# A change to a kernel

A Trainium2 kernel in raw Bass. Each change is traced through the code before it is run; then its result is given, and at the end why.

## The inputs

The reference program's inputs, by name, type and shape:

~~~text
x: float32 [3125, 32]
src: int32 [50000]
dst: int32 [50000]
edge_attr_3: float32 [50000, 3]
edge_weight: float32 [50000]
node_vec: float32 [3125]
L1_gnn_alpha1: float32 [1]
L1_gnn_alpha2: float32 [1]
L1_gnn_alpha3: float32 [1]
L1_gnn_alpha4: float32 [1]
L2_gnn_conv_w: float32 [3, 8, 32, 32]
L2_gnn_conv_b: float32 [3, 8, 32]
L2_gnn_wc: float32 [3, 3, 32]
L2_gnn_bg: float32 [3, 4, 32]
L3_gnn_stn1_w: float32 [125, 1, 64]
L3_gnn_stn1_b: float32 [64]
L3_gnn_stn2_w: float32 [125, 64, 64]
L3_gnn_stn2_b: float32 [64]
L3_gnn_stn3_w: float32 [64, 64]
L3_gnn_stn3_b: float32 [64]
L3_gnn_stn4_w: float32 [64, 3]
L3_gnn_stn4_b: float32 [3]
L3_gnn_conv_w: float32 [125, 32, 32]
L3_gnn_conv_b: float32 [32]
~~~

## The kernel

This version passes the check below. Parts that the changes do not touch are left out, as marked.

~~~python
from contextlib import ExitStack
import numpy as np
import concourse.bass as bass
from concourse import mybir
ALU = mybir.AluOpType
ACT = mybir.ActivationFunctionType
AX = mybir.AxisListType
F32 = mybir.dt.float32
F16 = mybir.dt.float16
BF16 = mybir.dt.bfloat16
I32 = mybir.dt.int32
P = 128
D = 32
SPLITS = 3
EPS = 1e-5
ITERS = 4
KS = 5
CELLS = KS - 1
NODE_ROWS = CELLS * CELLS * KS
def gnn_kernel(nc, x, src, dst, edge_attr, edge_weight, node_vec, alpha1, alpha2, alpha3, alpha4,
               conv_w, conv_b, wc, bg, stn1_w, stn1_b, stn2_w, stn2_b, stn3_w, stn3_b, stn4_w,
               stn4_b, sconv_w, sconv_b, out):
    N = x.shape[0]
    E = src.shape[0]
    LAYERS = conv_w.shape[0]
    H = stn2_w.shape[1]
    NP = 125
    NJ = N // NP
    assert NP * NJ == N and H == 2 * D
    U = 8
    B = U // 2
# ... lines 32 to 35 left out
    BANK = 512
    CHUNKS = [(c, min(BANK, N - c)) for c in range(0, N, BANK)]
    M = SPLITS * D + 1
    NOH = 4
    G = -(-(E + P * NJ) // (P * U)) * U
    GTURNS = G // U
# ... lines 42 to 48 stand in the diff
    ROUNDS = 1 + ITERS
# ... lines 50 to 55 stand in the diff
            return ctx.enter_context(nc.sbuf_tensor(name, shape, dt))
        def sem(name):
            return ctx.enter_context(nc.semaphore(name))
        tab_feat = nc.dram_tensor("tab_feat", (N, D), F32).ap()
        tab_t = nc.dram_tensor("tab_t", (N, 4), F32).ap()
        tab_z = [nc.dram_tensor(f"tab_z_{n}", (N * NODE_ROWS, 4 * c), F32).ap() for n, c in enumerate((H, D))]
        adj = nc.dram_tensor("adj", (NJ, NP, N), F32).ap()
        rows_dram = nc.dram_tensor("rows_dram", (P * G + T, PC), F32).ap()
        PS = ctx.enter_context(nc.psum_tensor("PS", [P, 8 * BANK], F32))
# ... lines 65 to 69 left out
        pay = sb("pay", [P, G, PC])
        basis = sb("basis", [P, G, 8])
        row2 = sb("row2", [P, 2, G], I32)
        dstg = sb("dstg", [P, G])
        block_of = sb("block_of", [1, G], I32)
        first_of = sb("first_of", [1, NJ + 1], I32)
        iota16 = sb("iota16", [P, N + 1], F16)
        iota_q = sb("iota_q", [P, NP])
# ... lines 78 to 81 left out
        fold = sb("fold", [M, D + 1])
# ... lines 83 to 89 stand in the diff
        oh = arena[:, 0:NOH * OHW].bitcast(BF16).rearrange("p (s n) -> p s n", s=NOH)
# ... lines 91 to 103 stand in the diff
        HC0 = HB0 + 2 * B * KS * KS
# ... lines 105 to 111 stand in the diff
        parts = sb("parts", [P, U, M + 1], BF16)
        pslot = sb("pslot", [P, 2, B, PC])
        slots = sb("slots", [P, 2, 2, B], I32)
# ... lines 115 to 118 left out
        accA = acc[0:NP, 0:N]
        pay0 = acc[:, 0:PC * T].rearrange("p (t c) -> p t c", c=PC)
        pos_i = sb("pos_i", [P, T], I32)
        xs, hs, cur = (sb(n, [NP, NJ, D]) for n in ("xs", "hs", "cur"))
# ... lines 123 to 141 stand in the diff
        gate_b = sb("gate_b", [NP, LAYERS, 3, D])
# ... lines 143 to 147 left out
        b1, b2, b3 = sb("b1", [NP, H]), sb("b2", [NP, H]), sb("b3", [NP, H])
        b4, bc = sb("b4", [NP, 3]), sb("bc", [NP, D])
        def tmp(width, at):
            return arena[0:NP, at:at + NJ * width].rearrange("p (j d) -> p j d", j=NJ)
        tmpA, tmpB = tmp(H, 0), tmp(H, NJ * H)
# ... lines 153 to 157 left out
        loaded_z = sem("loaded_z")
# ... lines 159 to 164 left out
        blocks_ready = sem("blocks_ready")
# ... lines 166 to 174 left out
        hat_sum = sem("hat_sum")
        gmsg_ready, gmsg_done = sem("gmsg_ready"), sem("gmsg_done")
# ... lines 177 to 180 left out
        gsum_done = sem("gsum_done")
# ... lines 182 to 186 left out
        table_built, table_stored = sem("table_built"), sem("table_stored")
        rows_ready = sem("rows_ready")
        edges_ready = sem("edges_ready")
        gathered = [sem(f"gathered{b}") for b in range(2)]
        raw_free = sem("raw_free")
        dve_loop = sem("dve_loop")
# ... lines 193 to 198 left out
        agg_copied = sem("agg_copied")
# ... lines 200 to 203 left out
        z_mm = sem("z_mm")
        z_dve, z_act = sem("z_dve"), sem("z_act")
        z_stored = [sem(f"z_stored{h}") for h in range(2)]
# ... lines 207 to 209 left out
        def gate(eng, name, s, value):
            eng.wait_ge(s, value)
# ... lines 212 to 219 stand in the diff
        n_rows = n_landed = n_raw = 0
        per_batch = {s: 16 * B * (2 if s[0] == "grouped" else 1) for s in GATHERS}
        for s in GATHERS:
            order[s], landed0[s], raw0[s] = n_rows, n_landed, n_raw
# ... lines 224 to 232 left out
        def _(sp):
            for h in range(2):
                sp.sem_inc(z_stored[h], 32)
            sp.sem_inc(a_stored, 32)
# ... lines 237 to 247 left out
            sp.dma_start(xs[:], node_rows(x)).then_inc(loaded, 16)
# ... lines 249 to 252 left out
            sp.dma_start(grouped_dram, pay[:].rearrange("p g c -> p (g c)")).then_inc(holes_stored, 16)
# ... lines 254 to 263 left out
            sp.dma_start(w4[:], stn4_w).then_inc(loaded_w, 16)
# ... lines 265 to 275 stand in the diff
                    for n in range(RING):
                        sp.wait_ge(a_used, k * NJ + RING * i + n + 1)
                        for p0, p1 in ((0, 112), (112, NP)):
# ... lines 279 to 303 stand in the diff
            sp.wait_ge(out_stored, 16)
# ... lines 305 to 366 left out
        def _(pe):
# ... lines 368 to 389 left out
            def transposes(view, width):
                n_tr[0] += 1
                pe.wait_ge(tr_ready, n_tr[0])
                for j in range(NJ):
                    c = BANK * (j // 4) + NP * (j % 4)
                    mm = pe.transpose(PS[0:width, c:c + NP], view[:, j, :], ident[0:NP, 0:NP])
                mm.then_inc(tr_done, 1)
            def products(lhs, rhs, cout, per_bank):
                n_mm[0] += 1
                pe.wait_ge(mm_ready, n_mm[0])
                for j in range(NJ):
                    c = BANK * (j // per_bank) + cout * (j % per_bank)
                    mm = pe.matmul(PS[0:NP, c:c + cout], lhs[:, NP * j:NP * j + NP], rhs,
                                   start=True, stop=True)
# ... lines 404 to 410 stand in the diff
                with pe.Fori(0, TURNS) as i:
                    for b in range(2):
                        pe.wait_ge(parts_ready, 2 * TURNS * k + 2 * i + b + 1)
                        for u in range(b * B, b * B + B):
                            pe.wait_ge(onehot_ready, t0 + U * i + u + 1)
                            for c, w in CHUNKS:
                                mm = pe.matmul(PS[0:M, c:c + w], parts[:, u, 0:M], oh[:, u % NOH, c:c + w],
                                               start=False, stop=False, skip_group_check=True)
                            mm.then_inc(tile_done, 1)
                for c, w in CHUNKS:
                    mm = pe.matmul(PS[0:M, c:c + w], zeros_l[:, 0:M], iota16[:, c:c + w], start=False, stop=True)
                mm.then_inc(sum_done, 1)
                pe.wait_ge(sum_copied, 2 * (ROUNDS + k + 1))
# ... lines 424 to 426 left out
                mm.then_inc(fold_done, 1)
            def adjacency():
                pe.sem_inc(ahot_used, 2)
                pe.wait_ge(blocks_ready, 1)
                pe.wait_ge(agg_copied, 1)
                with pe.Fori(0, NJ) as j:
# ... lines 433 to 437 left out
                    with pe.Fori(g0, g1) as g:
                        pe.wait_ge(ahot_ready, g + 1)
                        for c, w in CHUNKS:
                            mm = pe.matmul(PS[0:NP, c:c + w], srch2[:, bass.ds((g % 2) * P, NP)],
                                           oh2[:, bass.ds((g % 2) * 2 * OHW + c, w)],
                                           start=False, stop=True, skip_group_check=True)
                        mm.then_inc(ahot_used, 1)
# ... lines 445 to 451 stand in the diff
                        pe.wait_ge(a_loaded[n], 32 * (k * (NJ // RING) + i) + 32)
                        for m, c, w in DPARTS:
                            o = PS[D * (m % 4):D * (m % 4) + D, (m // 4) * BANK:(m // 4) * BANK + w]
# ... lines 455 to 461 stand in the diff
                    c = BANK * (j // 12) + 40 * (j % 12)
                    mm = pe.transpose(PS[0:NP, c:c + D], acc[0:D, j:N:NJ], ident[0:D, 0:D])
                mm.then_inc(fold_done, 1)
            def group_of(turn):
# ... lines 466 to 479 stand in the diff
                        pe.wait_ge(hat_ready, 2 * i + b + 1)
                        for u in range(B):
# ... lines 482 to 501 stand in the diff
                    c = (2 + 4 * (q % 2)) * BANK + u * P
                    mm = pe.transpose(PS[0:NP, c:c + P], grq[:, q % 2, u, :], ident[:, :])
                mm.then_inc(hot_turned, 1)
            def source_offsets(i, q):
                group = nc.values_load_multi_w_load_instructions(
                    block_of[0:1, bass.ds(B * i + B * q, B)], engines=(mybir.EngineType.PE,), min_val=0,
                    max_val=NJ - 1)[1]
                pe.wait_ge(hot_copied, i + q + 1)
                for u in range(B):
                    c = (3 + 4 * (q % 2)) * BANK + 4 * u
                    mm = pe.matmul(PS[:, c:c + 4], hotT[:, q % 2, u * P:(u + 1) * P],
                                   t4f[:, bass.ds(group[u] * 4, 4)], start=True, stop=True)
                mm.then_inc(tsrc_ready, 1)
            def build(n):
                width = (H, D)[n]
                pe.wait_ge(loaded_z, 16 * (n + 1))
                wz = wbuf if n == 0 else \
                    wbuf[0:D].rearrange("i k o -> i (k o)")[:, 0:KS ** 3 * D].rearrange("i (k o) -> i k o", o=D)
                per = BANK // width
                with pe.Fori(0, NJ) as j:
                    pe.wait_ge(z_in, NJ * n + j + 1)
                    for plane in range(KS):
                        if plane >= 1:
                            pe.wait_ge(z_dve, CELLS * (NJ * n + j) + max(plane - 1, 0) + 1)
                        if plane != 1:
                            pe.wait_ge(z_act, CELLS * (NJ * n + j) + max(plane - 2, 0) + 1)
                        for k0 in range(0, KS * KS, per):
                            k1 = min(k0 + per, KS * KS)
                            c = (plane % 2) * ZBANKS * BANK + k0 * width
                            mm = pe.matmul(PS[0:NP, c:c + (k1 - k0) * width], hcur[0:width, :],
                                           wz[0:width, plane * KS * KS + k0:plane * KS * KS + k1, :],
                                           start=True, stop=True)
                        mm.then_inc(z_mm, 1)
                        if n == 1 and plane >= 1:
                            source_offsets(SIDE * j, plane - 1)
                        if n == 1 and plane < SIDE:
                            turn_sources(SIDE * j, plane)
                if n == 1:
                    for q in range(SIDE * NJ, 2 * GTURNS):
                        turn_sources(0, q)
                        source_offsets(0, q)
            for stage in STAGES:
# ... lines 544 to 552 left out
                elif stage[0] == "hats":
                    hat_sums()
                    transposes(hsum[:, :, 0:KS ** 3], KS ** 3)
# ... lines 556 to 569 stand in the diff
        @block.scalar
        def _(act):
            n_ax = [0]
            def unary(pairs):
                n_ax[0] += 1
                act.wait_ge(ax_ready, n_ax[0])
                for out_, in_, f in pairs:
                    ins = nc.scalar.activation(out_, in_, f)
                ins.then_inc(ax_done, 1)
            def root(n):
                act.wait_ge(var_ready, n)
                nc.scalar.activation(st[:, 1, :], st[:, 0, :], ACT.Sqrt).then_inc(std_ready, 1)
            def set_rows(stage):
                if stage[0] == "pass":
                    rows = [src_i]
                else:
                    rows = [row2[:, 0, :], row2[:, 1, :]]
                with act.Fori(0, turns_of[stage]) as i:
                    for b in range(2):
                        gate(act, "act", raw_free, raw0[stage] + 2 * i + b + 1)
# ... lines 590 to 595 stand in the diff
            def offset_rows(i, q):
                gate(act, "act", raw_free, raw0[("offsets", 1)] + i + q + 1)
                nc.scalar.copy(slots[:, q % 2, 0, :],
                               row2[:, 0, bass.ds(B * i + B * q, B)]).then_inc(rows_ready, 1)
            def hot_back(i, q):
                act.wait_ge(hot_turned, i + q + 1)
                c = (2 + 4 * (q % 2)) * BANK
                nc.scalar.copy(hotT[:, q % 2], PS[0:NP, c:c + BANK]).then_inc(hot_copied, 1)
            def build(n):
                width = (H, D)[n]
                if n == 1:
                    offset_rows(0, 0)
                with act.Fori(0, NJ) as j:
                    for plane in range(1, KS):
                        if n == 1:
                            hot_back(SIDE * j, plane - 1)
                            offset_rows(SIDE * j, plane)
                        act.wait_ge(z_mm, KS * (NJ * n + j) + plane + 2)
                        act.wait_ge(z_dve, CELLS * (NJ * n + j) + plane + 1)
                        for d2 in range(2):
                            cp = nc.scalar.copy(*corner(plane, plane - 1, 1, d2, width))
                        cp.then_inc(z_act, 1)
                if n == 1:
                    for q in range(SIDE * NJ, 2 * GTURNS):
                        hot_back(0, q)
                        if q + 1 < 2 * GTURNS:
                            offset_rows(0, q + 1)
            act.sem_inc(z_act, 1)
            act.wait_ge(pay_ready, 1)
            def hand_edges(i, first):
                for b in range(2):
# ... lines 627 to 630 left out
                    nc.scalar.copy(slots[:, b, 0, :], pos_i[:, at]).then_inc(pslot_ready, 1)
# ... lines 632 to 636 left out
            act.wait_ge(edges_ready, 1)
            root(1)
            unary([(st[:, 7:9, :], st[:, 5:7, :], ACT.Sqrt)])
            for stage in STAGES:
                if stage[0] == "adj":
                    with act.Fori(0, NJ) as j:
                        act.wait_ge(a_sum, j + 1)
                        act.wait_ge(a_stored, 32 * j + 32)
# ... lines 645 to 662 stand in the diff
                    copy_sums(k)
                    unary([(g3[:, :, 0, :], g3[:, :, 0, :], ACT.Sigmoid), (g3[:, :, 1, :], g3[:, :, 1, :], ACT.Tanh)])
                    unary([(g3[:, :, 2, :], g3[:, :, 2, :], ACT.Sigmoid), (tmpA[:, :, 0:D], tmpB[:, :, 0:D], ACT.Tanh)])
                    if k == PASSES - 1:
                        root(4)
                elif stage[0] == "build":
                    build(0)
# ... lines 670 to 684 stand in the diff
            chain = [0]
            def link(ins):
                chain[0] += 1
                ins.then_inc(dve_chain, 1)
                dve.wait_ge(dve_chain, chain[0])
            def signal(s):
                dve.sem_inc(s, 1)
            TT = lambda o, a, b_, op: link(V.tensor_tensor(o, a, b_, op))
            TS = lambda o, a, s1, op0, s2=None, op1=None: link(
                V.tensor_scalar(o, a, s1, s2, op0, op1) if op1 is not None else V.tensor_scalar(o, a, s1, None, op0))
            CP = lambda o, a: link(V.tensor_copy(o, a))
            dve.sem_inc(dve_loop, 1)
            dve.sem_inc(hat_done, 2)
            dve.sem_inc(gmsg_done, 2)
            dve.sem_inc(z_dve, 1)
            dve.sem_inc(raw_free, 2)
# ... lines 701 to 798 left out
            with dve.Fori(0, TURNS) as i:
                for b in range(2):
                    at = bass.ds(U * i + b * B, B)
                    dve.wait_ge(qval_free, 2 * i + b + 1)
                    V.tensor_tensor(oneq[:, b], dst_q[:, at].unsqueeze(2).broadcast_to([P, B, NP]), qb, ALU.is_equal)
                    V.tensor_tensor(oner[:, b], dst_r[:, at].unsqueeze(2).broadcast_to([P, B, NJ]), rb,
                                    ALU.is_equal).then_inc(dve_loop, 1)
                    dve.wait_ge(dve_loop, 2 * NJ + 1 + 2 * i + b + 1)
                    V.tensor_tensor(qval[:, b], oner[:, b].unsqueeze(3).broadcast_to([P, B, NJ, 3]),
                                    val[:, at, :].unsqueeze(2).broadcast_to([P, B, NJ, 3]),
                                    ALU.mult).then_inc(qval_ready, 1)
# ... lines 810 to 816 stand in the diff
                TT(tB, tA, tA, ALU.mult)
                link(V.tensor_reduce(v, tB, AX.X, ALU.add))
                TS(v, v, 1.0 / D, ALU.mult, EPS, ALU.add)
# ... lines 820 to 824 left out
            def bcn(col, width=D):
                return col.unsqueeze(2).broadcast_to([NP, NJ, width])
            def adjacency():
                dve.sem_inc(a_copied, 2)
                signal(agg_copied)
                with dve.Fori(0, NJ) as j:
                    g0, g1 = nc.values_load_multi_w_load_instructions(
                        first_of[0:1, bass.ds(j, 2)], engines=(mybir.EngineType.DVE,), min_val=0, max_val=G)[1]
                    with dve.Fori(g0, g1) as g:
# ... lines 834 to 836 left out
                        V.tensor_scalar(oh2[:, bass.ds((g % 2) * 2 * OHW, N + 1)], iota16[:], dstg[:, bass.ds(g, 1)],
                                        None, ALU.is_equal).then_inc(ahot_ready, 1)
# ... lines 839 to 842 left out
            def dense_round(k):
# ... lines 844 to 849 stand in the diff
                cp.then_inc(sum_copied, 1)
# ... lines 851 to 855 left out
            DI, DW, DW2, RC, BI = 9, 10, 4, 11, 3
# ... lines 857 to 895 left out
            def transposed(width):
                signal(tr_ready)
                n_tr[0] += 1
                dve.wait_ge(tr_done, n_tr[0])
                CP(hT[0:width, 0:24 * NP].rearrange("c (a n) -> c a n", a=6),
                   PS[0:width, 0:6 * BANK].rearrange("c (a n) -> c a n", a=6)[:, :, 0:4 * NP])
                CP(hT[0:width, 24 * NP:25 * NP], PS[0:width, 6 * BANK:6 * BANK + NP])
            def product(to, cout, per_bank, bias):
                signal(mm_ready)
                n_mm[0] += 1
                dve.wait_ge(mm_done, n_mm[0])
                for a in range(0, NJ, per_bank):
                    n = min(per_bank, NJ - a)
                    c = BANK * (a // per_bank)
                    got = PS[0:NP, c:c + n * cout].rearrange("p (j d) -> p j d", d=cout)
                    if bias is None:
                        CP(to[:, a:a + n, :], got)
                    else:
                        TT(to[:, a:a + n, :], got, bias.unsqueeze(1).broadcast_to([NP, n, cout]), ALU.add)
            def bias_of(b_):
                return b_[:].unsqueeze(1).broadcast_to([NP, NJ, H])
# ... lines 917 to 920 left out
            def elu(v):
                TS(tmpA, v, 0.0, ALU.min)
                asked()
                TS(v, v, 0.0, ALU.max, -1.0, ALU.add)
                TT(v, v, tmpB, ALU.add)
# ... lines 926 to 936 left out
            def spline_basis(ps):
                pos, i0, one = knots(ps)
                q12 = arena[:, 9 * G:13 * G].rearrange("p (t q) -> p t q", q=4)
                rowf = arena[:, 13 * G:14 * G]
                side = (one, pos)
                for q in range(4):
                    TT(q12[:, :, q], side[q // 2][:, :, 0], side[q % 2][:, :, 1], ALU.mult)
                for g in range(2):
                    TT(basis[:, :, 4 * g:4 * g + 4], q12, side[g][:, :, 2:3].broadcast_to([P, G, 4]), ALU.mult)
                link(V.scalar_tensor_tensor(rowf, i0[:, :, 0], float(CELLS), i0[:, :, 1], ALU.mult, ALU.add))
                link(V.scalar_tensor_tensor(rowf, rowf, float(KS), i0[:, :, 2], ALU.mult, ALU.add))
                link(V.scalar_tensor_tensor(rowf, pay[:, :, 2], float(NODE_ROWS), rowf, ALU.mult, ALU.add))
                CP(row2[:, 0, :], rowf)
                TS(rowf, rowf, 1.0, ALU.add)
                CP(row2[:, 1, :], rowf)
            def hat_messages():
# ... lines 953 to 966 left out
                with dve.Fori(0, GTURNS) as i:
                    for b in range(2):
# ... lines 969 to 972 left out
                        V.tensor_tensor(hat12[:, b].rearrange("p u (k l) -> p u k l", k=KS),
                                        hats[:, 0, at, :].unsqueeze(3).broadcast_to([P, B, KS, KS]),
                                        hats[:, 1, at, :].unsqueeze(2).broadcast_to([P, B, KS, KS]),
                                        ALU.mult).then_inc(dve_loop, 1)
                        dve.wait_ge(dve_loop, base + 2 * i + b + 1)
# ... lines 978 to 981 left out
                loop0[0] = base + 2 * GTURNS
                dve.wait_ge(hat_sum, 1)
# ... lines 984 to 1013 stand in the diff
            def offsets(i, q):
                s = ("offsets", 1)
                b = q % 2
                us = slice(b * B, b * B + B)
                dve.wait_ge(tsrc_ready, i + q + 1)
                dve.wait_ge(gathered[b], landed0[s] + per_batch[s] // 2 * i + per_batch[s] * (q // 2 + 1))
                c = (3 + 4 * b) * BANK
                V.tensor_tensor(pay[:, bass.ds(B * i + B * q, B), 6:9], rawt[:, us, 0:3],
                                PS[:, c:c + 4 * B].rearrange("p (u c) -> p u c", c=4)[:, :, 0:3],
                                ALU.subtract).then_inc(raw_free, 1)
            def build(n):
                width = (H, D)[n]
                if n == 1:
                    source_onehots(0, 0)
                with dve.Fori(0, NJ) as j:
                    gate(dve, "dve", z_mm, KS * (NJ * n + j) + 1)
                    V.tensor_copy(hcur[0:width, :], hT[0:width, bass.ds(NP * j, NP)]).then_inc(z_in, 1)
                    for c1 in range(CELLS):
                        dve.wait_ge(z_mm, KS * (NJ * n + j) + c1 + 2)
                        if c1 >= 1:
                            dve.wait_ge(z_act, CELLS * (NJ * n + j) + c1 + 1)
                        dve.wait_ge(z_stored[c1 % 2], 32 * (2 * (NJ * n + j) + c1 // 2) + 32)
                        for d2 in range(2):
                            cp = V.tensor_copy(*corner(c1, c1, 0, d2, width))
                        cp.then_inc(z_dve, 1)
                        if n == 1:
                            source_onehots(SIDE * j, c1 + 1)
                            offsets(SIDE * j, c1)
                if n == 1:
                    for q in range(SIDE * NJ, 2 * GTURNS):
                        if q + 1 < 2 * GTURNS:
                            source_onehots(0, q + 1)
                        offsets(0, q)
                for h in range(2):
                    dve.wait_ge(z_stored[h], 32 + 32 * 2 * NJ * (n + 1))
# ... lines 1049 to 1065 left out
                TT(gate_b[:, :, g, :], cb[:, :, m, :], cb[:, :, m + 1, :], ALU.add)
                TT(gate_b[:, :, g, :], gate_b[:, :, g, :], gbg[:, :, own, :], ALU.add)
# ... lines 1068 to 1073 stand in the diff
            TT(xs[:], xs[:], cur[:], ALU.add)
            layernorm(2)
            CP(cur[:], hs[:])
            for r in range(ITERS):
                dense_round(1 + r)
                TS(cur[:], agg[:, :, 0:D], alphas[0:NP, 0:1], ALU.mult)
# ... lines 1080 to 1085 stand in the diff
                TT(cur[:], cur[:], bcn(st[:, DW, :]), ALU.mult)
                signal(table_built)
# ... lines 1088 to 1095 left out
                TT(g3[:, :, 2, :], g3[:, :, 2, :], tmpB[:, :, 0:D], ALU.add)
                CP(tmpB[:, :, 0:D], cur[:])
                asked()
# ... lines 1099 to 1127 stand in the diff
            build(1)
            dve.wait_ge(raw_free, 2 + raw0[("offsets", 1)] + 2 * GTURNS)
            TT(pay[:, :, 3:6], pay[:, :, 3:6], pay[:, :, 6:9], ALU.add)
# ... lines 1131 to 1137 stand in the diff
            signal(out_ready)
# ... lines 1139 to 1155 left out
~~~

## The check

Each version is built for the chip and then run in the instruction-level simulator with its race detector on. The run must end, and the outputs must be finite and agree with the reference within bounds. A version can fail by a data race, a semaphore race, a deadlock, NaN or inf, wrong values, a read of memory that it has not written, or a refusal by the build. The simulator fills memory that was never written with NaN and refuses most reads of bytes that still belong to an earlier tile. The race detector takes semaphore waits and drains, with what follows from them, as order. Queue order serves between TensorE's matmuls and transposes, except in the row-tile case below; on another engine it does not order a compute instruction's write after an earlier compute instruction's read, whatever the distance. It also counts as data races, when nothing orders them, two engines on one PSUM bank and 32-partition quadrant, reads included; two matmuls from different row tiles of one tiling mode into one bank and quadrant; and two Pool instructions in which different Q7 cores both read or both write the same 16 partitions, the cores being counted from each operand's start partition. A wait on an engine's compute instruction covers its earlier compute instructions. Most reads of SBUF or PSUM bytes last written under another tensor's name are refused, padding included.

## Change 1, to the kernel above

~~~diff
--- before.py
+++ after.py
@@ -42,7 +42,6 @@
     PC = 9
     ZROWS = CELLS * KS
     ZS = ZROWS * 4 * H
-    SIDE = CELLS
     ZBANKS = 4
     KP1 = KS ** 3 + 1
     PASSES = LAYERS
@@ -50,6 +49,10 @@
     RING = 5
     DB = 448
     DPARTS = [(n, c, min(DB, N - c)) for n, c in enumerate(range(0, N, DB))]
+    SIDE = RING - 1
+    SLOTS = NJ // RING * SIDE
+    assert SIDE == CELLS and SIDE % 2 == 0 and 2 * GTURNS >= 2 + ROUNDS * SLOTS and GTURNS * 2 >= NJ * SIDE
+    GSUM0 = 4
     ctx = ExitStack()
     with ctx:
         def sb(name, shape, dt=F32):
@@ -83,7 +86,9 @@
         zeros_l = sb("zeros_l", [P, P], BF16)
         zeros_f = sb("zeros_f", [P, P])
         alphas = sb("alphas", [P, 4])
-        arena = sb("arena", [P, 2 * ZS])
+        arena = sb("arena", [P, max(2 * ZS, U * 8 * H + 2 * N)])
+        wb = sb("wb", [P, KS ** 3 * H])
+        hT = sb("hT", [P, NJ * NP])
         OHW = (N + 2) // 2
         oh2 = arena[:, 0:2 * OHW].bitcast(BF16)
         srch2 = arena[:, NOH * OHW:NOH * OHW + P].bitcast(BF16)
@@ -91,13 +96,12 @@
         RAW0 = NOH * OHW
         rawf = arena[:, RAW0:RAW0 + U * D].rearrange("p (u r) -> p u r", u=U)
         raw = arena[:, 0:U * 8 * H].rearrange("p (u r) -> p u r", u=U)
-        grq = arena[:, U * 8 * H:U * 8 * H + 2 * B * NP].rearrange("p (b u q) -> p b u q", b=2, u=B)
-        GM0 = U * 8 * H + 2 * B * NP
-        gmsg = arena[:, GM0:GM0 + 2 * B * H].rearrange("p (b u f) -> p b u f", b=2, u=B)
+        grq = wb[:, 2 * N:2 * N + 2 * B * NP].rearrange("p (b u q) -> p b u q", b=2, u=B)
+        gmsg = wb[:, 2 * N + 2 * B * NP:2 * N + 2 * B * (NP + H)].rearrange("p (b u f) -> p b u f", b=2, u=B)
         FREE0 = ZROWS * 4 * D
         rawt = arena[:, FREE0:FREE0 + U * 4].rearrange("p (u r) -> p u r", u=U)
         hotT = arena[0:NP, FREE0 + U * 4:FREE0 + U * 4 + 2 * BANK].rearrange("p (b n) -> p b n", b=2)
-        assert FREE0 + U * 4 + 2 * BANK <= U * 8 * H and GM0 <= ZS
+        assert FREE0 + U * 4 + 2 * BANK <= ZS
         hats = arena[:, 9 * G:24 * G].rearrange("p (c g k) -> p c g k", c=3, k=KS)
         HB0 = 0
         hat12 = arena[:, HB0:HB0 + 2 * B * KS * KS].rearrange("p (b u k) -> p b u k", b=2, u=B)
@@ -105,7 +109,7 @@
         hat123 = arena[:, HC0:HC0 + 2 * B * KP1].rearrange("p (b u k) -> p b u k", b=2, u=B)
         HQ0 = HC0 + 2 * B * KP1
         hatq = arena[:, HQ0:HQ0 + 2 * B * NP].rearrange("p (b u q) -> p b u q", b=2, u=B)
-        zs = arena[:, :].rearrange("p (h c) -> p h c", h=2)
+        zs = arena[:, 0:2 * ZS].rearrange("p (h c) -> p h c", h=2)
         oneq = arena[:, 0:2 * B * NP].rearrange("p (b u q) -> p b u q", b=2, u=B)
         oner = arena[:, 1000:1000 + 2 * B * NJ].rearrange("p (b u r) -> p b u r", b=2, u=B)
         qval = arena[:, 1200:1200 + 2 * B * NJ * 3].rearrange("p (b u r v) -> p b u r v", b=2, u=B, v=3)
@@ -123,19 +127,18 @@
         agg = sb("agg", [NP, NJ, D + 1])
         lcur = sb("lcur", [NP, RING, D])
         h64 = sb("h64", [NP, NJ, H])
-        hT = sb("hT", [P, NJ * NP])
         hcur = sb("hcur", [H, NP])
         scal = sb("scal", [NP, NJ, 3])
         nvec = sb("nvec", [NP, NJ])
         st = sb("st", [NP, 12, NJ])
         t4 = sb("t4", [NP, NJ, 4])
         t4f = t4[:].rearrange("p j c -> p (j c)")
-        wb = sb("wb", [P, KS ** 3 * H])
         wbuf = wb[0:H, :].rearrange("i (k o) -> i k o", o=H)
         hot_g = arena[:, 6 * T:6 * T + NJ * T // 2].bitcast(F16)
         run_g = wb[:, 0:NJ * T // 2].bitcast(F16)
         attr0 = wb[:, NJ * T // 2:NJ * T // 2 + 3 * T].rearrange("p (t c) -> p t c", c=3)
-        ring = [arena[0:NP, n * N:(n + 1) * N] for n in range(3)] + [wb[0:NP, n * N:(n + 1) * N] for n in range(2)]
+        ring = [arena[0:NP, U * 8 * H + n * N:U * 8 * H + (n + 1) * N] for n in range(2)] + \
+            [wb[0:NP, n * N:(n + 1) * N] for n in range(2)] + [hT[0:NP, 0:N]]
         st128 = sb("st128", [P, 6, NJ])
         hsum = arena[0:NP, 0:NJ * KP1].rearrange("p (j k) -> p j k", k=KP1)
         gate_w = sb("gate_w", [D, LAYERS, 3, D])
@@ -212,8 +215,8 @@
             eng.sem_inc(gate_pass[name], 1)
         def node_rows(ap):
             return ap.rearrange("(p j) d -> p j d", p=NP)
-        STAGES = [("adj", 0)] + [("dense", k) for k in range(ROUNDS)] + [("pass", k) for k in range(PASSES)]
-        STAGES += [("hats", 0), ("build", 0), ("grouped", 0), ("offsets", 1), ("grouped", 1)]
+        STAGES = [("adj", 0), ("hats", 0), ("build", 0)] + [("dense", k) for k in range(ROUNDS)] + [("grouped", 0)]
+        STAGES += [("pass", k) for k in range(PASSES)] + [("offsets", 1), ("grouped", 1)]
         GATHERS = [s for s in STAGES if s[0] in ("pass", "offsets", "grouped")]
         turns_of = {s: TURNS if s[0] == "pass" else GTURNS for s in GATHERS}
         order, landed0, raw0 = {}, {}, {}
@@ -265,11 +268,23 @@
             for b in range(2):
                 sp.wait_ge(scattered[b], 16 * B * TURNS)
             sp.dma_start(pay[:].rearrange("p g c -> p (g c)"), grouped_dram).then_inc(pay_loaded, 16)
+            sp.wait_ge(blocks_ready, 1)
+            sp.dma_start(wbuf[:], stn2_w.rearrange("k i o -> i k o")).then_inc(loaded_z, 16)
             with sp.Fori(0, NJ) as j:
                 sp.wait_ge(a_copied, 2 * j + 4)
                 for p0, p1 in ((0, 112), (112, NP)):
                     sp.dma_start(adj[bass.ds(j, 1), p0:p1].squeeze(0), accA[p0:p1]).then_inc(a_stored, 16)
+            def store_table(n, width):
+                zt = tab_z[n].rearrange("(p j c r) f -> j c p (r f)", p=NP, j=NJ, c=CELLS)
+                with sp.Fori(0, NJ) as j:
+                    for c1 in range(CELLS):
+                        sp.wait_ge(z_act, CELLS * (NJ * n + j) + c1 + 2)
+                        for p0, p1 in ((0, 112), (112, NP)):
+                            sp.dma_start(zt[bass.ds(j, 1), c1, p0:p1].squeeze(0),
+                                         zs[p0:p1, c1 % 2, 0:ZROWS * 4 * width]).then_inc(z_stored[c1 % 2], 16)
+            store_table(0, H)
             sp.wait_ge(a_stored, 32 * NJ + 32)
+            sp.wait_ge(edges_ready, 2)
             sp.sem_inc(a_used, RING)
             for k in range(ROUNDS):
                 with sp.Fori(0, NJ // RING) as i:
@@ -279,25 +294,14 @@
                             sp.dma_start(ring[n][p0:p1], adj[bass.ds(RING * i + n, 1), p0:p1].squeeze(0)
                                          ).then_inc(a_loaded[n], 16)
             sp.wait_ge(a_used, RING + NJ * ROUNDS)
-            sp.dma_start(wbuf[:], stn2_w.rearrange("k i o -> i k o")).then_inc(loaded_z, 16)
-            for k in range(PASSES):
-                sp.wait_ge(table_built, k + 1)
-                sp.dma_start(node_rows(tab_feat), cur[:]).then_inc(table_stored, 16)
-            def store_table(n, width):
-                zt = tab_z[n].rearrange("(p j c r) f -> j c p (r f)", p=NP, j=NJ, c=CELLS)
-                with sp.Fori(0, NJ) as j:
-                    for c1 in range(CELLS):
-                        sp.wait_ge(z_act, CELLS * (NJ * n + j) + c1 + 2)
-                        for p0, p1 in ((0, 112), (112, NP)):
-                            sp.dma_start(zt[bass.ds(j, 1), c1, p0:p1].squeeze(0),
-                                         zs[p0:p1, c1 % 2, 0:ZROWS * 4 * width]).then_inc(z_stored[c1 % 2], 16)
-            store_table(0, H)
-            sp.wait_ge(z_mm, KS * NJ + 1)
             sp.dma_start(wbuf[0:D].rearrange("i k o -> i (k o)")[:, 0:KS ** 3 * D]
                          .rearrange("i (k o) -> i k o", o=D),
                          sconv_w.rearrange("k i o -> i k o")).then_inc(loaded_z, 16)
-            sp.wait_ge(table_built, PASSES + 1)
+            sp.wait_ge(table_built, 1)
             sp.dma_start(node_rows(tab_t), t4[:]).then_inc(t_stored, 16)
+            for k in range(PASSES):
+                sp.wait_ge(table_built, k + 2)
+                sp.dma_start(node_rows(tab_feat), cur[:]).then_inc(table_stored, 16)
             store_table(1, D)
             sp.wait_ge(out_ready, 1)
             sp.dma_start(node_rows(out), xs[:]).then_inc(out_stored, 16)
@@ -404,7 +408,7 @@
                 mm.then_inc(mm_done, 1)
             def edge_pass(k):
                 t0 = k * T
-                pe.wait_ge(agg_copied, 2 + ROUNDS + k)
+                pe.wait_ge(agg_copied, 4 + ROUNDS + k)
                 for c, w in CHUNKS:
                     pe.matmul(PS[0:M, c:c + w], zeros_l[:, 0:M], iota16[:, c:c + w], start=True, stop=False)
                 s = ("pass", k)
@@ -445,7 +449,7 @@
                     pe.matmul(PS[0:1, 7 * BANK:7 * BANK + 1], zeros_l[:, 0:1], iota16[:, 0:1], start=True,
                               stop=True).then_inc(a_sum, 1)
             def dense_round(k):
-                pe.wait_ge(agg_copied, 2 + k)
+                pe.wait_ge(agg_copied, 4 + k)
                 with pe.Fori(0, NJ // RING) as i:
                     pe.wait_ge(lcur_ready, k * (NJ // RING) + i + 1)
                     for n in range(RING):
@@ -455,7 +459,9 @@
                             mm = pe.matmul(o, lcur[:, n, :], ring[n][:, c:c + w], start=False, stop=True,
                                            skip_group_check=True)
                         mm.then_inc(a_used, 1)
-                pe.matmul(PS[0:1, 7 * BANK:7 * BANK + 1], zeros_l[:, 0:1], iota16[:, 0:1], start=True,
+                        if n < SIDE:
+                            grouped_batch(SIDE * i + k * SLOTS, n)
+                pe.matmul(PS[0:1, 3 * BANK:3 * BANK + 1], zeros_l[:, 0:1], iota16[:, 0:1], start=True,
                           stop=True).then_inc(dense_done, 1)
                 pe.wait_ge(sum_copied, 2 * (k + 1))
                 for j in range(NJ):
@@ -466,14 +472,14 @@
                 return nc.values_load_multi_w_load_instructions(
                     block_of[0:1, bass.ds(U * turn, U)], engines=(mybir.EngineType.PE,), min_val=0,
                     max_val=NJ - 1)[1]
-            def zero_banks(first, last):
-                for c in range(0, 7 * BANK, BANK):
+            def zero_banks(b0, b1, first, last):
+                for c in range(b0 * BANK, b1 * BANK, BANK):
                     mm = pe.matmul(PS[0:NP, c:c + BANK], zeros_l[:, 0:NP], iota16[:, 0:BANK], start=first, stop=last)
                 return mm
             def hat_sums():
                 pe.wait_ge(blocks_ready, 1)
-                pe.wait_ge(agg_copied, 2 + ROUNDS + PASSES)
-                zero_banks(True, False)
+                pe.wait_ge(agg_copied, 2)
+                zero_banks(0, 7, True, False)
                 with pe.Fori(0, GTURNS) as i:
                     group = group_of(i)
                     for b in range(2):
@@ -482,20 +488,32 @@
                             mm = pe.matmul(PS[0:NP, bass.ds(group[b * B + u] * P, KP1)], hatq[:, b, u, :],
                                            hat123[:, b, u, :], start=False, stop=False, skip_group_check=True)
                         mm.then_inc(hat_done, 1)
-                zero_banks(False, True).then_inc(hat_sum, 1)
-            def grouped_pass(n):
-                width = (H, D)[n]
-                pe.wait_ge(agg_copied, 3 + ROUNDS + PASSES + n)
-                zero_banks(True, False)
+                zero_banks(0, 7, False, True).then_inc(hat_sum, 1)
+            def grouped_batch(i, q):
+                group = nc.values_load_multi_w_load_instructions(
+                    block_of[0:1, bass.ds(B * i + B * q, B)], engines=(mybir.EngineType.PE,), min_val=0,
+                    max_val=NJ - 1)[1]
+                pe.wait_ge(gmsg_ready, i + q + 1)
+                for u in range(B):
+                    mm = pe.matmul(PS[0:NP, bass.ds(group[u] * H + GSUM0 * BANK, H)], grq[:, q % 2, u, :],
+                                   gmsg[:, q % 2, u, :], start=False, stop=False, skip_group_check=True)
+                mm.then_inc(gmsg_done, 1)
+            def grouped_rest():
+                for q in range(ROUNDS * SLOTS, 2 * GTURNS):
+                    grouped_batch(0, q)
+                zero_banks(GSUM0, 8, False, True).then_inc(gsum_done, 1)
+            def grouped_last():
+                pe.wait_ge(agg_copied, 4 + ROUNDS + PASSES)
+                zero_banks(0, 2, True, False)
                 with pe.Fori(0, GTURNS) as i:
                     group = group_of(i)
                     for b in range(2):
-                        pe.wait_ge(gmsg_ready, 2 * (GTURNS * n + i) + b + 1)
+                        pe.wait_ge(gmsg_ready, 2 * (GTURNS + i) + b + 1)
                         for u in range(B):
-                            mm = pe.matmul(PS[0:NP, bass.ds(group[b * B + u] * width, width)], grq[:, b, u, :],
-                                           gmsg[:, b, u, 0:width], start=False, stop=False, skip_group_check=True)
+                            mm = pe.matmul(PS[0:NP, bass.ds(group[b * B + u] * D, D)], grq[:, b, u, :],
+                                           gmsg[:, b, u, 0:D], start=False, stop=False, skip_group_check=True)
                         mm.then_inc(gmsg_done, 1)
-                zero_banks(False, True).then_inc(gsum_done, 1)
+                zero_banks(0, 2, False, True).then_inc(gsum_done, 1)
             def turn_sources(i, q):
                 pe.wait_ge(hot_ready, i + q + 1)
                 for u in range(B):
@@ -556,14 +574,18 @@
                     products(hT[0:KS ** 3], w1[:, :], H, 8)
                     transposes(h64, H)
                 elif stage[0] == "grouped":
-                    grouped_pass(stage[1])
-                    if stage[1] == 0:
+                    if stage[1] == 1:
+                        grouped_last()
+                    else:
+                        grouped_rest()
                         transposes(h64, H)
                         products(hT[0:H], w3[:, :], H, 8)
                         transposes(h64, H)
                         products(hT[0:H], w4[:, :], 3, 25)
                 elif stage[0] == "build":
                     build(0)
+                    pe.wait_ge(agg_copied, 3)
+                    zero_banks(GSUM0, 8, True, False)
                 elif stage[0] == "offsets":
                     transposes(hs, D)
                     build(1)
@@ -590,6 +612,11 @@
                         for g, r in enumerate(rows):
                             cp = nc.scalar.copy(slots[:, b, g, :], r[:, bass.ds(U * i + b * B, B)])
                         cp.then_inc(rows_ready, 1)
+            def grouped_rows(i, q):
+                gate(act, "act", raw_free, raw0[("grouped", 0)] + i + q + 1)
+                at = bass.ds(B * i + B * q, B)
+                nc.scalar.copy(slots[:, q % 2, 0, :], row2[:, 0, at])
+                nc.scalar.copy(slots[:, q % 2, 1, :], row2[:, 1, at]).then_inc(rows_ready, 1)
             def copy_sums(k):
                 act.wait_ge(sum_done, k + 1)
                 nc.scalar.copy(accS[:, 1536:N], PS[0:M, 1536:N]).then_inc(sum_copied, 1)
@@ -645,18 +672,22 @@
                         nc.scalar.copy(accA[:, 3 * BANK:N], PS[0:NP, 3 * BANK:N]).then_inc(a_copied, 1)
                 elif stage[0] == "dense":
                     k = stage[1]
+                    if k == 0:
+                        act.wait_ge(edges_ready, 2)
+                        grouped_rows(0, 0)
+                        grouped_rows(0, 1)
                     act.wait_ge(dense_in, k + 1)
                     with act.Fori(0, NJ // RING) as i:
                         gate(act, "act", a_used, k * NJ + RING * i + RING)
                         nc.scalar.copy(lcur[:], cur[:, bass.ds(RING * i, RING), :]).then_inc(lcur_ready, 1)
+                        for q in range(2, 2 + SIDE):
+                            grouped_rows(SIDE * i + k * SLOTS, q)
                     act.wait_ge(dense_done, k + 1)
                     for m, c, w in DPARTS[4:]:
                         cp = nc.scalar.copy(acc[0:D, c:c + w], PS[D * (m % 4):D * (m % 4) + D, BANK:BANK + w])
                     cp.then_inc(sum_copied, 1)
                     if k == 0:
                         root(2)
-                    if k == ROUNDS - 1:
-                        root(3)
                 elif stage[0] == "pass":
                     k = stage[1]
                     set_rows(stage)
@@ -670,15 +701,17 @@
                 elif stage[0] == "offsets":
                     act.wait_ge(edges_ready, 3)
                     build(1)
-                else:
-                    if stage[0] != "hats":
-                        act.wait_ge(edges_ready, {("grouped", 0): 2, ("grouped", 1): 4}[stage])
-                        set_rows(stage)
-                    if stage == ("hats", 0):
-                        unary([(tmpB, tmpA, ACT.Exp)])
-                    if stage == ("grouped", 0):
-                        unary([(tmpB, tmpA, ACT.Exp)])
-                        unary([(tmpB, tmpA, ACT.Exp)])
+                elif stage == ("hats", 0):
+                    unary([(tmpB, tmpA, ACT.Exp)])
+                elif stage == ("grouped", 0):
+                    for q in range(ROUNDS * SLOTS + 2, 2 * GTURNS):
+                        grouped_rows(0, q)
+                    unary([(tmpB, tmpA, ACT.Exp)])
+                    unary([(tmpB, tmpA, ACT.Exp)])
+                    root(3)
+                elif stage == ("grouped", 1):
+                    act.wait_ge(edges_ready, 4)
+                    set_rows(stage)
         @block.vector
         def _(dve):
             V = nc.vector
@@ -810,7 +843,8 @@
             loop0 = [2 * NJ + 1 + 2 * TURNS]
             def layernorm(n):
                 m, v = st[:, 2, :], st[:, 0, :]
-                tA, tB = (hT[0:NP, n * NJ * D:(n + 1) * NJ * D].rearrange("p (j d) -> p j d", j=NJ) for n in range(2))
+                tA, tB = (h64[:].rearrange("p j f -> p (j f)")[:, h * NJ * D:(h + 1) * NJ * D]
+                          .rearrange("p (j d) -> p j d", j=NJ) for h in range(2))
                 link(V.tensor_reduce(m, xs[:], AX.X, ALU.add))
                 TS(m, m, -1.0 / D, ALU.mult)
                 TT(tA, xs[:], m.unsqueeze(2).broadcast_to([NP, NJ, D]), ALU.add)
@@ -844,6 +878,9 @@
                 link(V.memset(PS[:, 0:2 * BANK], 0.0))
                 signal(agg_copied)
                 signal(dense_in)
+                with dve.Fori(0, NJ // RING) as i:
+                    for q in range(SIDE):
+                        grouped_batch(SIDE * i + k * SLOTS, q)
                 dve.wait_ge(dense_done, k + 1)
                 for m, c, w in DPARTS[:4]:
                     cp = V.tensor_copy(acc[0:D, c:c + w], PS[D * m:D * m + D, 0:w])
@@ -984,30 +1021,34 @@
                 CP(hsum[:, 0:24, :].rearrange("p (a j) d -> p a j d", a=6),
                    PS[0:NP, 0:6 * BANK].rearrange("p (a j d) -> p a j d", a=6, j=4)[:, :, :, 0:KP1])
                 CP(hsum[:, 24, :], PS[0:NP, 6 * BANK:6 * BANK + KP1])
-            def grouped_pass(n):
+            def grouped_step(n, m, at, b, landed):
                 width = (H, D)[n]
-                s = ("grouped", n)
+                us = slice(b * B, b * B + B)
+                dve.wait_ge(gmsg_done, m + 2 * GTURNS * n + 1)
+                V.tensor_tensor(grq[:, b], pay[:, at, 0:1].broadcast_to([P, B, NP]),
+                                iota_q[:].unsqueeze(1).broadcast_to([P, B, NP]), ALU.is_equal)
+                dve.wait_ge(gathered[b], landed)
+                rr = raw[:, us, 0:8 * width].rearrange("p u (c f) -> p u c f", f=width)
+                V.tensor_tensor(rr, rr, basis[:, at, :].unsqueeze(3).broadcast_to([P, B, 8, width]),
+                                ALU.mult).then_inc(dve_loop, 1)
+                dve.wait_ge(dve_loop, m + gbase[n] + 1)
+                V.tensor_reduce(gmsg[:, b, :, 0:width],
+                                raw[:, us, 0:8 * width].rearrange("p u (c f) -> p u f c", f=width), AX.X,
+                                ALU.add).then_inc(raw_free, 1)
+                dve.wait_ge(raw_free, m + 2 + raw0[("grouped", n)] + 1)
+                dve.sem_inc(gmsg_ready, 1)
+            def grouped_batch(i, q):
+                s = ("grouped", 0)
+                grouped_step(0, i + q, bass.ds(B * i + B * q, B), q % 2,
+                             per_batch[s] // 2 * i + landed0[s] + per_batch[s] * (q // 2 + 1))
+            def grouped_last():
+                s = ("grouped", 1)
                 signal(agg_copied)
-                base = loop0[0]
                 with dve.Fori(0, GTURNS) as i:
                     for b in range(2):
-                        at = bass.ds(U * i + b * B, B)
-                        us = slice(b * B, b * B + B)
-                        dve.wait_ge(gmsg_done, 2 * (GTURNS * n + i) + b + 1)
-                        V.tensor_tensor(grq[:, b], pay[:, at, 0:1].broadcast_to([P, B, NP]),
-                                        iota_q[:].unsqueeze(1).broadcast_to([P, B, NP]), ALU.is_equal)
-                        dve.wait_ge(gathered[b], landed0[s] + per_batch[s] * i + per_batch[s])
-                        rr = raw[:, us, 0:8 * width].rearrange("p u (c f) -> p u c f", f=width)
-                        V.tensor_tensor(rr, rr, basis[:, at, :].unsqueeze(3).broadcast_to([P, B, 8, width]),
-                                        ALU.mult).then_inc(dve_loop, 1)
-                        dve.wait_ge(dve_loop, base + 2 * i + b + 1)
-                        V.tensor_reduce(gmsg[:, b, :, 0:width],
-                                        raw[:, us, 0:8 * width].rearrange("p u (c f) -> p u f c", f=width), AX.X,
-                                        ALU.add).then_inc(raw_free, 1)
-                        dve.wait_ge(raw_free, 2 + raw0[s] + 2 * i + b + 1)
-                        dve.sem_inc(gmsg_ready, 1)
-                loop0[0] = base + 2 * GTURNS
-                dve.wait_ge(gsum_done, n + 1)
+                        grouped_step(1, 2 * i + b, bass.ds(U * i + b * B, B), b,
+                                     landed0[s] + per_batch[s] * i + per_batch[s])
+                dve.wait_ge(gsum_done, 2)
             def source_onehots(i, q):
                 V.tensor_tensor(grq[:, q % 2], pay[:, bass.ds(B * i + B * q, B), 0:1].broadcast_to([P, B, NP]),
                                 iota_q[:].unsqueeze(1).broadcast_to([P, B, NP]), ALU.is_equal).then_inc(hot_ready, 1)
@@ -1068,6 +1109,20 @@
             dve.wait_ge(pay_loaded, 16)
             TS(dstg[:], pay[:, :, 2], -float(MID), ALU.add)
             adjacency()
+            hat_messages()
+            TS(st[:, RC, :], hsum[:, :, KS ** 3], 1.0, ALU.max)
+            link(V.reciprocal(st[:, RC, :], st[:, RC, :]))
+            transposed(KS ** 3)
+            product(h64, H, 8, None)
+            TT(h64[:], h64[:], bcn(st[:, RC, :], H), ALU.mult)
+            TT(h64[:], h64[:], bias_of(b1), ALU.add)
+            elu(h64[:])
+            transposed(H)
+            build(0)
+            spline_basis(pay[:, :, 3:6])
+            signal(edges_ready)
+            gbase = [loop0[0], None]
+            signal(agg_copied)
             TT(cur[:], hs[:], bcn(st[:, DI, :]), ALU.mult)
             dense_round(0)
             TT(cur[:], agg[:, :, 0:D], bcn(st[:, DI, :]), ALU.mult)
@@ -1080,6 +1135,20 @@
                 TT(cur[:], cur[:], bcn(st[:, BI, :]), ALU.add)
                 TS(cur[:], cur[:], 0.0, ALU.max)
             TT(xs[:], xs[:], cur[:], ALU.add)
+            for q in range(ROUNDS * SLOTS, 2 * GTURNS):
+                grouped_batch(0, q)
+            loop0[0] = gbase[0] + 2 * GTURNS
+            dve.wait_ge(gsum_done, 1)
+            TT(h64[:], PS[0:NP, GSUM0 * BANK:GSUM0 * BANK + NJ * H].rearrange("p (j f) -> p j f", f=H), bcn(st[:, RC, :], H), ALU.mult)
+            TT(h64[:], h64[:], bias_of(b2), ALU.add)
+            elu(h64[:])
+            transposed(H)
+            product(h64, H, 8, b3[:])
+            elu(h64[:])
+            transposed(H)
+            product(t4[:, :, 0:3], 3, 25, b4[:])
+            link(V.memset(t4[:, :, 3:4], 0.0))
+            signal(table_built)
             layernorm(3)
             CP(cur[:], hs[:])
             for l in range(LAYERS):
@@ -1099,29 +1168,6 @@
                 TT(cur[:], g3[:, :, 2, :], tmpA[:, :, 0:D], ALU.mult)
             TT(xs[:], xs[:], cur[:], ALU.add)
             layernorm(4)
-            hat_messages()
-            TS(st[:, RC, :], hsum[:, :, KS ** 3], 1.0, ALU.max)
-            link(V.reciprocal(st[:, RC, :], st[:, RC, :]))
-            transposed(KS ** 3)
-            product(h64, H, 8, None)
-            TT(h64[:], h64[:], bcn(st[:, RC, :], H), ALU.mult)
-            TT(h64[:], h64[:], bias_of(b1), ALU.add)
-            elu(h64[:])
-            transposed(H)
-            build(0)
-            spline_basis(pay[:, :, 3:6])
-            signal(edges_ready)
-            grouped_pass(0)
-            TT(h64[:], PS[0:NP, 0:NJ * H].rearrange("p (j f) -> p j f", f=H), bcn(st[:, RC, :], H), ALU.mult)
-            TT(h64[:], h64[:], bias_of(b2), ALU.add)
-            elu(h64[:])
-            transposed(H)
-            product(h64, H, 8, b3[:])
-            elu(h64[:])
-            transposed(H)
-            product(t4[:, :, 0:3], 3, 25, b4[:])
-            link(V.memset(t4[:, :, 3:4], 0.0))
-            signal(table_built)
             CP(row2[:, 0, :], pay[:, :, 2])
             signal(edges_ready)
             transposed(D)
@@ -1131,7 +1177,8 @@
             TS(pay[:, :, 3:6], pay[:, :, 3:6], 0.0, ALU.max, 1.0, ALU.min)
             spline_basis(pay[:, :, 3:6])
             signal(edges_ready)
-            grouped_pass(1)
+            gbase[1] = loop0[0]
+            grouped_last()
             TT(cur[:], PS[0:NP, 0:NJ * D].rearrange("p (j f) -> p j f", f=D), bcn(st[:, RC, :]), ALU.mult)
             TT(cur[:], cur[:], bc[:].unsqueeze(1).broadcast_to([NP, NJ, D]), ALU.add)
             TT(xs[:], xs[:], cur[:], ALU.add)
~~~

### Trace

1. Hunks in order.
 - SIDE, SLOTS and GSUM0=4 are defined.
 - arena grows; wb and hT are declared earlier.
 - grq and gmsg move from arena to wb; zs is cut to 2*ZS.
 - ring becomes two arena slices, two wb slices and hT.
 - STAGES puts hats, build 0 and grouped 0 around the dense rounds.
 - SP: stn2_w load, table-0 store, ring loads, sconv_w load and table stores are reordered.
 - PE: agg_copied thresholds change, `grouped_batch` enters the dense loop, the dummy matmul goes from bank 7 to bank 3, `zero_banks` takes bounds.
 - ACT: `grouped_rows`; root(3) moves.
 - DVE: layernorm scratch moves to h64, `grouped_step` is added, and the STN front half runs before the dense rounds.

2. Sizes. The hT copies use 25 groups, so NJ=25 and N=3125. ZS=20*4*64=5120 and 2*ZS=10240. The other term is 8*8*64+2*3125=10346, so arena grows by 106 words, 424 bytes per partition. raw is arena 0:4096; the ring slices are 4096:7221 and 7221:10346. In wb (8000 words) the ring takes 0:6250, grq 6250:7250 and gmsg 7250:7762. hotT ends at 2560+32+1024=3616, below 5120. No two live views overlap here.

3. agg_copied. Signals: adjacency 1, hats 2 (line left out, but the old threshold 2+ROUNDS+PASSES needs one there), the new `signal(agg_copied)` 3, dense k 4+k, pass k 9+k, grouped_last 9+PASSES. PE waits for 1, 2, 3, `4 + k`, `4 + ROUNDS + k` and `4 + ROUNDS + PASSES`. All agree.

4. Do batch numbers meet? SLOTS=20. DVE and PE take batch 20k+4i+q with q=0..3: first trip 0..3, k=2 i=2 48..51, last 96..99, then the rest from 100. ACT issues rows 0 and 1, then q=2..5: first trip 2..5, last 98..101, then from 102. The assertion `2 * GTURNS >= 2 + ROUNDS * SLOTS` covers 101.

5. Semaphores per batch. raw0 is 0 for grouped 0 and raw_free starts at 2. Rows m wait for m+1, so rows 2 wait for 3, which batch 0's reduce gives. gmsg_done starts at 2; batch m waits for m+1, so the overwrite of grq[m%2] and gmsg[m%2] follows PE batch m-2. Landed: per_batch is 16*4*2=128; for m=50 (i=48, q=2), 64*48+128*2=3328=128*26, the 26th landing in buffer 0. dve_loop waits for gbase+m+1, and loop0 is advanced by 2*GTURNS afterwards. grouped 1 adds 2*GTURNS to gmsg_done and its own raw0. The counts close.

6. Can the loop deadlock? ACT at i copies lcur, then issues rows 4i+2..4i+5, needing DVE through batch 4i+3. That needs PE through 4i+1, which needs lcur (already copied) and a_loaded. SP's a_used start of 5 lets five slices load at once. ACT's next lcur needs a_used 5(i+1)+5, from PE's five matmul groups, whose batches need DVE only through 4i+3. No cycle. Later, root(2) follows round 0's rows: rows 21 need batch 19, which DVE finishes before layernorm(2).

7. PSUM in the dense rounds. The seven DPARTS use banks 0 and 1, the turn-back transposes banks 0..2, the dummy bank 3. Sums occupy 2048:3648, banks 4..7, eight 64-wide groups per bank, so none crosses a bank. `zero_banks(GSUM0, 8, True, False)` is the only first matmul there. The Trainium skill's PSUM page says first_mm clears only the bank written, so dense and transpose flags leave the sums' bits alone. ACT reads bank 1 and DVE bank 0 after dense_done while PE waits for sum_copied. Before the zeroing, DVE's build waits for every z_stored, behind z_act and z_dve, so bank 4..7 readers are done at agg_copied 3.

8. New ring memory. SP waits for `edges_ready, 2`, given after build(0) and spline_basis, so zs, hT, stn2_w and spline scratch are finished. grq's first write in wb follows the last z_mm, on which DVE waited. hT is rewritten by `transposed` only after gsum_done, behind all PE ring reads. sconv_w loads after `a_used, RING + NJ * ROUNDS`, and its 4000 columns end before grq at 6250. Pass rawf (from 6252) and oh overlap the ring in arena; table_built k+2 comes after gsum_done. Pool's waits are left out.

9. stn2_w now lands in wb over run_g and attr0 during adjacency. The added `sp.wait_ge(blocks_ready, 1)`, after pay_loaded, guards it. The readers of run_g and attr0 are in lines left out; no printed line reads them later.

10. layernorm scratch: 2*25*32=1600 words equals h64's width. At layernorm(2) h64 is dead, since its last transpose passed tr_done before build(0). At layernorm(3) product(t4) is done. Closed. hs and xs are not touched by the STN half, and RC=11 collides with no other printed st column.

11. table_built: 1 is now t4 and `k + 2` is pass k, matching DVE's order. t_stored precedes the offset gathers. unary calls: one in hats, two in grouped 0, then root(3), matching elu, elu, elu, layernorm(3). edges_ready 2, 3, 4 keep their order.

12. New neighbour: hat_sums directly follows adjacency. Its `zero_banks(0, 7, True, False)` writes banks 3..6, which ACT reads in `nc.scalar.copy(accA[:, 3 * BANK:N], ...)` for j=24. PE's printed wait is agg_copied 2, from DVE. Does DVE's signal follow ACT's last copy? Formerly the ring loads behind a_stored gave that order, but dense used none of banks 3..6 there. DVE's adjacency tail, lines 839 to 842, is left out. Its own half of the copy needs a_sum, a_stored and one copy, mirroring ACT's three lines; four lines stand there, leaving room for a closing wait on a_copied. This is not proved, and it is the one real doubt.

13. hat_sums against DVE's half of that copy: the agg_copied signal comes after later chained DVE instructions in hat_messages, if its signal line lies behind any link; that line is also hidden. hat arena writes over oh2 and srch2 follow a_sum NJ, on which DVE's copy must wait.

14. Weighing. All printed counters, banks and overlays close, including the riskiest new overlay, ring[4] in hT, closed by `sp.wait_ge(edges_ready, 2)`. The riskiest access is PE's zeroing of banks 3..6 behind ACT's last adjacency copy; if the hidden tail carries no such wait, a PSUM data race comes first. No printed line shows a failure, so a pass is the forecast, with a data race as the alternative.

Verdict before the run: it passes the check (chance of passing: 64 in 100).

### Result

The version passed the check.

## Why change 1 passed

A near version deadlocked:

~~~text
DeadlockException: Deadlock detected!
simulate(): machine quiescent with 8 timeline(s) still parked — deadlock:
  Core 0: ACT waits for DVE, DVE waits for PL, PL waits for ACT.
  The program has branches, so an instruction said to be still to come may never run.
  Core 0: ACT is stuck at I-5997 (Activation, kernel.py:603): var_ready (Sem141) is 2 and must be >= 3. DVE I-7832 (EventSemaphore, just before kernel.py:857) would add 1, but comes 38 instructions after I-7757, where DVE is stuck; 1 more instruction would add to it.
[cut]
~~~

From that version to this one:

~~~diff
--- before.py
+++ after.py
@@ -689,6 +689,4 @@
                     if k == 0:
                         root(2)
-                    if k == ROUNDS - 1:
-                        root(3)
                 elif stage[0] == "pass":
                     k = stage[1]
@@ -711,4 +709,5 @@
                     unary([(tmpB, tmpA, ACT.Exp)])
                     unary([(tmpB, tmpA, ACT.Exp)])
+                    root(3)
                 elif stage == ("grouped", 1):
                     act.wait_ge(edges_ready, 4)
~~~

The place that the near version broke is ACT's queue order at `root(3)`. `root(n)` waits for var_ready n, and layernorm(3) supplies the third increment.

In this change DVE runs the leftover batches, `for q in range(ROUNDS * SLOTS, 2 * GTURNS)`, and two elu calls before layernorm(3). Each leftover batch waits on `gathered[b]`. ACT issues slot rows for those gathers in `grouped_rows`: the dense loop reaches rows 101, and rows from 102 come only in stage ("grouped", 0). The passing version puts `root(3)` there, after those rows and both Exp requests, matching DVE's order.

The near version kept `if k == ROUNDS - 1: root(3)` in the dense stage, ahead of the rows. Its message shows the ring: "ACT waits for DVE, DVE waits for PL, PL waits for ACT". ACT finds var_ready at 2 and needs 3, and DVE's increment comes 38 instructions after the point where DVE is stuck. DVE's wait is likely `gathered[b]` in a leftover batch, and Pool's likely the rows; the message names neither semaphore.

The rule, from code and message: an engine blocked in program order cannot issue the later work that its awaited signal needs.

On a chip. No chip run of this version is shown, and a pass in the simulator leaves that open.

The trace in hindsight. The forecast was right. Step 11 came closest to deciding it: it sets root(3) after both elu requests. It never says that rows from 102, counted in step 4, must also precede root(3), and step 6 tests deadlock only inside the loop and at root(2).

Step 8 is false in "the last z_mm, on which DVE waited". DVE's largest build(0) wait is 5*24+3+2=125, plane 3. ACT waits for 126, and z_act, then z_stored, carry that to DVE, so the order still holds.

Steps 3, 9, 12 and 13 rest partly on left-out lines, and step 12 guesses at the hidden tail. The pass settles the doubts of 9, 12 and 13 for the check only.

To carry over. When stages are interleaved across engines, compare each engine's blocking waits in program order, and check that no wait sits ahead of work which the awaited engine still needs, directly or through a third engine.
